# A change to a kernel

A Trainium2 kernel in raw Bass. Each change is traced through the code before it is run; then its result is given, and at the end why.

## The inputs

From the reference program:

~~~python
kernel_name = 'mk_adj_preln_d2_adj_r2_f3b90c'
~~~

The reference program's inputs, by name, type and shape:

~~~text
x: float32 [8192, 128]
adj: float32 [8192, 8192]
L0_gnn_weight: float32 [128, 128]
L0_gnn_att_weight: float32 [4, 64]
L1_gnn_W_msg: float32 [128, 128]
L1_gnn_b_msg: float32 [128]
L1_gnn_W_ih: float32 [384, 128]
L1_gnn_W_hh: float32 [384, 128]
L1_gnn_b_ih: float32 [384]
L1_gnn_b_hh: float32 [384]
~~~

## The kernel

This version passes the check below. Parts that the changes do not touch are left out, as marked.

~~~python
from contextlib import ExitStack
import numpy as np
import concourse.bass as bass
from concourse import mybir
F32 = mybir.dt.float32
BF16 = mybir.dt.bfloat16
I32 = mybir.dt.int32
ALU = mybir.AluOpType
ACT = mybir.ActivationFunctionType
AX = mybir.AxisListType
P = 128
N, D = 8192, 128
# ... lines 13 to 15 left out
G = 4
NG = T // G
# ... lines 18 to 22 left out
IBITS = 10
WORDS = 592
HALF = WORDS // 2
LAST = N - (BITS - 1) * WORDS
CUT = (0, BITS // 2 * WORDS, N)
PIECE = CUT[1]
SEG = [(0, HALF // 2), (HALF // 2, HALF)]
CAND = 4 * 8
LEVELS = 3
K = 16
KR = K - 2
NEI0 = (127 + IBITS) * WORDS
W_DMAS = 4
A_DMAS = 2 * H
B_DMAS = 7
XC = 16
HN = N // 2
E2 = 10
# ... lines 41 to 47 stand in the diff
def gat_gru_kernel(nc, x, adj, weight, att, W_msg, b_msg, W_ih, W_hh, b_ih, b_hh, out):
    ctx = ExitStack()
    with ctx:
        def sb(name, shape, dt=F32):
            return ctx.enter_context(nc.sbuf_tensor(name, shape, dt))
        def sem(name):
            return ctx.enter_context(nc.semaphore(name))
        wh_table = nc.dram_tensor("wh_table", [N, TW], F32, kind="Internal").ap()
        g_table = nc.dram_tensor("g_table", [N, D], F32, kind="Internal").ap()
        adj_values = adj.rearrange("i (j o) -> (i j) o", o=1)
# ... lines 58 to 64 left out
        idx2 = sb("idx2", [P, NG, E2], I32)
        val2 = sb("val2", [P, NG, E2])
        edge_row2 = sb("edge_row2", [P, NG, E2])
# ... lines 68 to 71 left out
        ones_f = sb("ones_f", [P, P])
        shift = sb("shift", [P, P])
        wrap = sb("wrap", [P, P])
        pid_low = sb("pid_low", [P, 1])
        ones1 = sb("ones1", [P, 1])
        pid = sb("pid", [P, 1])
# ... lines 78 to 80 left out
        tri = sb("tri", [P, P])
# ... lines 82 to 91 left out
        adj_in = sb("adj_in", [P, SLOTS, PIECE])
# ... lines 93 to 97 left out
        nbr = sb("nbr", [P, G, K])
        first2 = sb("first2", [P, G, 2])
        send = sb("send", [P, G, K])
# ... lines 101 to 109 left out
        logit_c = scr[:, 0:G * K * H].rearrange("p (g k h) -> p g k h", g=G, k=K)
        recv = sb("recv", [P, G, K])
# ... lines 112 to 115 left out
        checks = sb("checks", [P, 5, NG])
        over = sb("over", [P, 14])
        unsure = sb("unsure", [P, NG, E2])
        late = sb("late", [P, G, K])
        count = sb("count", [P, 3, G])
        total = sb("total", [P, G])
        spill = sb("spill", [P, 2, G])
        base2 = sb("base2", [P, 2, G + 1])
        off2 = sb("off2", [P, 2, 2, G])
        valid2 = sb("valid2", [P, 2, G + 1])
        send2 = sb("send2", [P, G, C2])
        dsend = sb("dsend", [P, G, C2])
        dsend_over = sb("dsend_over", [P, G - 1, C2])
        after_off = sb("after_off", [P, 2, 2 * G, P])
        place2 = sb("place2", [P, 2, G + 1])
        edge_j2 = sb("edge_j2", [P, E2])
        row_f2 = sb("row_f2", [P, E2])
        row_i2 = sb("row_i2", [P, E2], I32)
        val_idx2 = sb("val_idx2", [P, 2, E2], I32)
        over1 = sb("over1", [P, 1])
        empty = sb("empty", [P, 2 * T])
        over_f = sb("over_f", [1, 1])
        over_i = sb("over_i", [1, 1], I32)
        valid = sb("valid", [P, 2, G, K])
# ... lines 140 to 142 left out
        ownT = sb("ownT", [P, 2, G, P])
# ... lines 144 to 146 left out
        pen = sb("pen", [P, G, K])
# ... lines 148 to 168 left out
        sel2 = st0[:].rearrange("p t s -> p (t s)")[:, 0:E2 * K].rearrange("p (e k) -> p e k", e=E2)
        picked2 = st0[:].rearrange("p t s -> p (t s)")[:, E2 * K:2 * E2 * K].rearrange("p (e k) -> p e k", e=E2)
# ... lines 171 to 194 left out
        late_arena2 = after_off[:].rearrange("p h k r -> p (h k r)")
# ... lines 196 to 226 left out
        gen_u = adj_in[:, 3, 9 * P:10 * P]
        gen_out = adj_in[:, 3, 10 * P:11 * P]
        gen_cols = adj_in[:, 3, 11 * P:19 * P].rearrange("p (k i) -> p k i", k=2 * H)
        ps = ctx.enter_context(nc.psum_tensor("ps", [P, 8, 512], F32))
        ps_small = ps[:, 4, :]
        ps_off = ps_small[:, 0:G]
        ps_recv = ps_small[:, 16:16 + G * K].rearrange("p (g k) -> p g k", g=G)
        ps_pm = ps_small[:, 96:96 + G * 2 * H].rearrange("p (g k) -> p g k", g=G)
        ps_c = ps_small[:, 160:160 + G * KR * (H + 1)].rearrange("p (g k c) -> p g k c", g=G, k=KR)
# ... lines 236 to 248 stand in the diff
        w_in = sem("w_in")
        adj_sem = [sem(f"adj_in{i}") for i in range(SLOTS)]
        iota_done = sem("iota_done")
        const_done = sem("const_done")
        var_done = sem("var_done")
        sd_done = sem("sd_done")
        ln0_done = sem("ln0_done")
        wtr_done = sem("wtr_done")
        wtr_out = sem("wtr_out")
# ... lines 258 to 261 left out
        table_rows = sem("table_rows")
# ... lines 263 to 265 left out
        whbar_done = sem("whbar_done")
# ... lines 267 to 279 left out
        off2_mm = sem("off2_mm")
# ... lines 281 to 368 left out
        def unit(q, h):
            return q if h and q < PRE else (PRE + q if q < PRE else 2 * q + 1 - h)
        def group_of(n):
            return n if n < PRE else (n - PRE if n < 2 * PRE else n // 2)
        def turn_bank(q):
            return 4 if q in (4, 9) else 7
        def schedule(eng, body):
            for s in range(NG):
                do = "".join(k for n, k in enumerate("ctbg") if 0 <= s - n < NG)
                body(s, s % 2, do)
        with nc.Block() as block:
# ... lines 380 to 392 left out
            def _(pool):
# ... lines 394 to 416 left out
                def values(s):
                    pool.wait_ge(idx2_done, s + 1)
                    for k in range(E2):
# ... lines 420 to 424 left out
                def early_rows(q):
                    n = unit(q, 1)
                    for k in range(5):
                        nc.gpsimd.indirect_dma_start(
                            out=edges_in[:, n % RING2, k, :], out_offset=None, in_=g_table[0:HN, :],
                            in_offset=bass.IndirectOffsetOnAxis(ap=idx2[:, q, 5 + k:6 + k], axis=0),
                        ).then_inc(edges_landed[n % RING2], 16)
                for q in range(NG):
                    pool.wait_ge(table_rows, q + 1)
                    pool.dma_start(wh_rows[:, tiles(q * G), :], t_bufs[q % TBUFS]).then_inc(table_out[q % TBUFS], 16)
                for n in range(TBUFS):
                    pool.wait_ge(table_out[n], 16 * ((NG - 1 - n) // TBUFS + 1))
                rows(0)
                for s in range(1, NG - 1):
                    values(s - 1)
                    rows(s)
# ... lines 441 to 453 stand in the diff
                act.dma_start(wx[:, 0:D], weight).then_inc(w_in, 16)
                act.dma_start(w_raw[:, 0, :], W_msg).then_inc(w_in, 16)
                act.dma_start(w_raw[:, 1:4, :], W_ih.rearrange("(c p) d -> p c d", p=P)).then_inc(w_in, 16)
                act.dma_start(w_raw[:, 4:7, :], W_hh.rearrange("(c p) d -> p c d", p=P)).then_inc(w_in, 16)
                for c in range(1, T // XC, 2):
                    act.dma_start(x1[:, c * XC:(c + 1) * XC, :], x_rows[:, c * XC:(c + 1) * XC, :]).then_inc(x_in[c], 16)
                def deviation0(c):
                    act.wait_ge(var_done, c + 1)
                    nc.scalar.activation(sd0[:, c * XC:(c + 1) * XC], var0[:, c * XC:(c + 1) * XC], ACT.Sqrt, bias=epsc[:, 0:1]) \
# ... lines 463 to 469 left out
                def indicate(s, t, half):
# ... lines 471 to 476 left out
                    nc.scalar.activation(ind[:, t % 2, a:b], adj_in[:, slot, 0:b - a].bitcast(I32), ACT.Relu, bias=1.0, scale=-1.0,
                                         accum_out=empty[:, bass.ds(tile * 2 + half, 1)]).then_inc(ind_done, 1)
# ... lines 479 to 485 left out
                def h2_columns(s):
                    act.wait_ge(h2tr_mm, s + 1)
                    nc.scalar.copy(hT[:, 0], ps_tr).then_inc(h2T_done, 1)
                def message_out(s, par):
                    act.wait_ge(g_mm, s + 1)
                    if not isinstance(s, int) or s >= 2:
                        act.wait_ge(g_out[par], (s - par) * 8)
                    nc.scalar.copy(g_buf[:, par, :, 0:D], ps_tr).then_inc(g_copied, 1)
                    act.wait_ge(g_copied, s + 1)
                    act.dma_start(g_rows[:, tiles(s * G), :], g_buf[:, par, :, 0:D]).then_inc(g_out[par], 16)
                def spread(s):
                    act.wait_ge(pm_done, s + 1)
                    nc.scalar.copy(pm3[:, :, 0, :], pm[:])
                    nc.scalar.copy(pm3[:, :, 1, :], pm[:])
                    act.wait_ge(pm_mm, s + 1)
                    nc.scalar.copy(pm3[:, :, 2, :], ps_pm).then_inc(pm3_done, 1)
# ... lines 502 to 504 left out
                def exps(s):
                    act.wait_ge(lg_done, s + 1)
                    nc.scalar.activation(ex[:], lg[:], ACT.Exp).then_inc(ex_done, 1)
# ... lines 508 to 510 left out
                def normed(q):
                    if q >= 2:
                        act.wait_ge(turned2, q - 1)
                    for t in range(G):
                        ins = nc.scalar.activation(h2r[:, q % 2, t, :], x1[:, q * G + t, :], ACT.Relu,
                                                   bias=nmr1[:, q * G + t:q * G + t + 1], scale=rs1[:, q * G + t:q * G + t + 1])
                    ins.then_inc(h2r_done, 1)
# ... lines 518 to 522 left out
                def body(s, par, do):
# ... lines 524 to 546 left out
                    if "g" in do:
                        h2_columns(s - 3)
# ... lines 549 to 552 left out
                    if "g" in do:
                        message_out(s - 3, 1 - par)
                    if "c" in do:
                        scan(3, 0)
                    if "b" in do:
                        spread(s - 2)
                    if "c" in do:
                        scan(3, 1)
                    if "b" in do:
                        exps(s - 2)
                schedule(act, body)
                normed(0)
                normed(1)
# ... lines 566 to 591 stand in the diff
                message_out(NG - 1, (NG - 1) % 2)
            @block.tensor
            def _(pe):
                pe.wait_ge(const_done, 2)
                pe.wait_ge(w_in, W_DMAS * 16)
                nc.tensor.transpose(ps[:, 5, 0:P], wx[:, 0:D], ident[:]).then_inc(wtr_done, 1)
                for c in range(7):
                    ins = nc.tensor.transpose(ps[:, 6 + c // 4, (c % 4) * P:(c % 4 + 1) * P], w_raw[:, c, :], ident[:])
                ins.then_inc(wtr_done, 1)
                pe.wait_ge(att_in, A_DMAS * 16)
# ... lines 602 to 611 left out
                def project(q):
                    pe.wait_ge(hT_done, q + 1)
                    if q >= 1:
                        pe.wait_ge(table_rows, q)
# ... lines 616 to 619 left out
                def mean_row():
                    pe.wait_ge(hbar_done, 1)
                    pe.wait_ge(table_rows, NG)
# ... lines 623 to 650 left out
                def rest_logits(s, par, busy):
                    pe.wait_ge(crest_done, s + 1)
                    if busy:
                        pe.wait_ge(recv_done, s + 2)
                    for t in range(G):
                        ins = nc.tensor.matmul(ps_c[:, t].rearrange("p k c -> p (k c)"), ownT[:, par, t, :],
                                               cm_rest[:, t].rearrange("p k c -> p (k c)"), start=True, stop=True)
                    ins.then_inc(c_mm, 1)
                def list_places(s, busy):
# ... lines 660 to 662 left out
                    nc.tensor.matmul(ps_off, tri[:], rest[:], start=True, stop=True).then_inc(off_done, 1)
                def maxima(s, par):
                    pe.wait_ge(pm_done, s + 1)
                    for t in range(G):
                        ins = nc.tensor.matmul(ps_pm[:, t, :], own[:, par, t, :], pm[:, t, :], start=True, stop=True)
                    ins.then_inc(pm_mm, 1)
# ... lines 669 to 673 left out
                def aggregate(s, par):
                    pe.wait_ge(weighted, s + 1)
                    for t in range(G):
                        o = ps[:, 5 + t // 2, (t % 2) * TW:(t % 2 + 1) * TW]
                        nc.tensor.matmul(o, ident[:], rows_in[:, par, t, 0, :], start=True, stop=False)
                        nc.tensor.matmul(o, ident[:], rows_in[:, par, t, 1, :], start=False, stop=False)
                        ins = nc.tensor.matmul(o, ownT[:, par, t, :], rows_in[:, par, t, 2, :], start=False, stop=True)
                    ins.then_inc(agg_mm, 1)
                def message_columns(s):
                    pe.wait_ge(h2_done, s + 1)
                    if not isinstance(s, int) or s >= 1:
                        pe.wait_ge(g_copied, s)
                    for t in range(G):
                        ins = nc.tensor.transpose(ps_tr[:, t, :], h2[:, t, :], ident[:])
                    ins.then_inc(h2tr_mm, 1)
                def message_rows(s):
                    pe.wait_ge(h2T_done, s + 1)
                    for t in range(G):
                        ins = nc.tensor.matmul(ps_tr[:, t, :], hT[:, 0, t, :], wT[:, 0, :], start=True, stop=True)
# ... lines 693 to 722 stand in the diff
                    if "g" in do:
                        aggregate(s - 3, 1 - par)
                    if "c" in do:
                        pack(s, 0)
                    if "b" in do:
                        send_lists2(s - 2)
                    if "t" in do:
                        list_places(s - 1, "g" in do)
                    if "c" in do:
# ... lines 732 to 736 left out
                    if "g" in do:
                        message_rows(s - 3)
                    if "c" in do:
                        pack(s, 2)
                    if "b" in do:
                        rest_logits(s - 2, par, "t" in do)
                    if "t" in do:
                        places2(s - 1)
                    if "b" in do:
                        maxima(s - 2, par)
                    if "t" in do:
                        neighbours2(s - 1)
                    if "c" in do:
                        pack(s, 3)
                def turn2(q):
                    pe.wait_ge(h2r_done, q + 1)
                    if q == 0:
                        pe.wait_ge(seg_done, T)
                    if q >= 2:
                        pe.wait_ge(cols2_done, q - 1)
                    for t in range(G):
# ... lines 758 to 786 stand in the diff
                pe.wait_ge(over_done, 1)
                nc.tensor.transpose(ps[0:1, 3, 0:P], over1[:], ident[:]).then_inc(over_mm, 1)
            @block.vector
            def _(dve):
                V = nc.vector
                steps = [0]
                def link(ins):
                    steps[0] += 1
                    ins.then_inc(dve_step, 1)
                    dve.wait_ge(dve_step, steps[0])
# ... lines 797 to 815 left out
                V.tensor_copy(pid[:], pid_i[:])
# ... lines 817 to 821 left out
                for t in range(G):
                    V.tensor_scalar(iota1[:, t * P:(t + 1) * P], iota[:], float(t * P + 1), None, ALU.add)
                V.memset(ones_f[:], 1.0)
                V.memset(count[:], 0.0)
                V.memset(base2[:], -float(P))
                V.tensor_scalar(pid_low[:], pid[:], -float(P), None, ALU.add)
                V.tensor_scalar(pid1[:], pid[:], 1.0, None, ALU.add)
                V.tensor_scalar(ident[:], iota[:], pid[:, 0:1], None, ALU.is_equal)
                link(V.tensor_scalar(tri[:], iota[:], pid[:, 0:1], None, ALU.is_gt))
                V.tensor_scalar(shift[:], iota[:], pid1[:, 0:1], None, ALU.is_equal)
                V.tensor_scalar(wrap[:], iota1[:, 0:P], pid_low[:, 0:1], 2.0, ALU.subtract, ALU.is_equal)
                for b in range(BITS):
                    V.tensor_scalar(bit_w[:, b, :], ident[:], -float(1 << (b + IBITS)), None, ALU.mult)
                for t in range(G):
                    V.tensor_copy(send[:, t, K - 1:K], pid1[:])
                    ins = V.tensor_scalar(send2[:, t, C2 - 1:C2], pid1[:], float(t * P), None, ALU.add)
# ... lines 838 to 843 left out
                def variance0(c):
# ... lines 845 to 850 left out
                    V.tensor_tensor(half, st[:, :, 1], st[:, :, 4], ALU.subtract)
# ... lines 852 to 867 left out
                def table(q):
# ... lines 869 to 874 left out
                    V.tensor_copy(t_bufs[q % TBUFS].rearrange("p (b t) c -> p b t c", b=2), v[:, :, :, 0:TW]) \
                        .then_inc(table_rows, 1)
                def mean_row():
                    dve.wait_ge(hT_done, NG)
                    link(V.tensor_reduce(hbar[:], hsum[:], AX.X, ALU.add))
# ... lines 880 to 896 left out
                def woven(m):
# ... lines 898 to 908 left out
                    if m == 15:
                        dve.wait_ge(whbar_mm, 1)
                        V.tensor_copy(whbar[:], ps[:, 5, 0:D]).then_inc(whbar_done, 1)
# ... lines 912 to 918 left out
                def decode(s):
                    dve.wait_ge(seg_done, s * G + G)
                    link(V.tensor_scalar(cand_i[:], cand[:], 0.0, None, ALU.max))
                    V.tensor_scalar(word_i[:], cand_i[:], (1 << IBITS) - 1, None, ALU.bitwise_and)
                    link(V.tensor_scalar(bits_i[:], cand_i[:], ((1 << BITS) - 1) << IBITS, None, ALU.bitwise_and))
                    link(V.tensor_copy(bits[:], bits_i[:]))
                    for n in range(LEVELS):
                        V.tensor_scalar(top[:].bitcast(I32), bits[:].bitcast(I32), 0x7F800000, None, ALU.bitwise_and)
                        link(V.tensor_scalar(expo[:], bits[:].bitcast(I32), 23, None, ALU.logical_shift_right))
                        V.scalar_tensor_tensor(out=taken[:, :, n * CAND:(n + 1) * CAND], in0=expo[:], scalar=float(WORDS),
                                               in1=word_i[:], op0=ALU.mult, op1=ALU.add)
                        link(V.tensor_tensor(bits[:], bits[:], top[:], ALU.subtract))
                    V.tensor_reduce(checks[:, 0, bass.ds(s, 1)], bits[:].rearrange("p g c -> p (g c)"), AX.X, ALU.max)
                    link(V.tensor_reduce(checks[:, 1, bass.ds(s, 1)], cand[:].rearrange("p g (s e) -> p (g s) e", e=8)[:, :, 7],
                                         AX.X, ALU.max))
                def list_neighbours(s, par):
# ... lines 935 to 943 left out
                    V.tensor_scalar(valid[:, par], nbr[:], float(NEI0), None, ALU.is_ge)
                    V.tensor_scalar(send[:, :, 0:KR], nbr[:, :, 2:K], float(NEI0), 0.0, ALU.subtract, ALU.max)
                    link(V.tensor_scalar(first2[:], nbr[:, :, 0:2], float(NEI0), None, ALU.subtract))
                    V.tensor_reduce(checks[:, 2, bass.ds(s, 1)], nbr[:, :, K - 1], AX.X, ALU.max)
                    V.tensor_reduce(rest[:], valid[:, par, :, 2:K], AX.X, ALU.add).then_inc(rest_done, 1)
                def list_edges(s, par):
# ... lines 950 to 952 left out
                    V.tensor_reduce(checks[:, 3, bass.ds(s, 1)], list_end[:], AX.X, ALU.max)
# ... lines 954 to 956 left out
                    for t in range(G):
                        ins = V.scalar_tensor_tensor(out=own[:, par, t, :], in0=iota[:], scalar=list_end[:, t:t + 1],
                                                     in1=below[:, t, :], op0=ALU.is_lt, op1=ALU.subtract)
                    ins.then_inc(own_done, 1)
                def edge_indices(s, par):
                    dve.wait_ge(recv_done, s + 1)
                    V.tensor_scalar(valid3[:, par, :, 2], recv[:, :, K - 1], 0.0, None, ALU.is_gt)
                    V.tensor_copy(valid3[:, par, :, 0:2], valid[:, par, :, 0:2])
                    link(V.tensor_scalar(place[:], recv[:, :, KR], -1.0, pid[:, 0:1], ALU.mult, ALU.add))
                    link(V.tensor_tensor(sel[:, par], iota[:, 0:KR].unsqueeze(1).to_broadcast([P, G, KR]),
                                         place[:].unsqueeze(2).to_broadcast([P, G, KR]), ALU.is_equal))
                    link(V.tensor_tensor(picked[:], sel[:, par], recv[:, :, 0:KR], ALU.mult))
                    V.tensor_copy(idx[:, :, 0:2], first2[:])
# ... lines 970 to 975 stand in the diff
                def child_logits(s, par):
                    dve.wait_ge(gathered[par], (s - par) * (3 * G * 8) + 3 * G * 16)
                    mask = valid3[:, par]
                    V.tensor_tensor(cm[:, :, :, 0:H], rows_in[:, par, :, :, D:TW],
                                    mask.unsqueeze(3).to_broadcast([P, G, 3, H]), ALU.mult)
                    link(V.tensor_copy(cm[:, :, :, H], mask))
                    V.tensor_tensor(cm_rest[:], sel[:, par].unsqueeze(3).to_broadcast([P, G, KR, H + 1]),
                                    cm[:, :, 2, :].unsqueeze(2).to_broadcast([P, G, KR, H + 1]), ALU.mult) \
                        .then_inc(crest_done, 1)
                def row_maximum(s, par):
                    dve.wait_ge(c_mm, s + 1)
                    V.tensor_scalar(pen[:, :, 0:2], valid3[:, par, :, 0:2], -1.0, BIG, ALU.add, ALU.mult)
                    link(V.tensor_scalar(pen[:, :, 2:K], ps_c[:, :, :, H], -1.0, BIG, ALU.add, ALU.mult))
                    V.tensor_tensor(logit_c[:, :, 0:2, :], cm[:, :, 0:2, 0:H],
                                    pen[:, :, 0:2].unsqueeze(3).to_broadcast([P, G, 2, H]), ALU.add)
                    link(V.tensor_tensor(logit_c[:, :, 2:K, :], ps_c[:, :, :, 0:H],
                                         pen[:, :, 2:K].unsqueeze(3).to_broadcast([P, G, KR, H]), ALU.add))
                    V.tensor_copy(pm[:, :, 0:H], parent[:, tiles(s * G), :])
                    link(V.tensor_reduce(cmax[:], logit_c[:].rearrange("p g k h -> p g h k"), AX.X, ALU.max))
                    link(V.tensor_tensor(smax[:], cmax[:], pm[:, :, 0:H], ALU.add))
                    V.scalar_tensor_tensor(out=pm[:, :, H:2 * H], in0=smax[:], scalar=ALPHA, in1=smax[:],
                                           op0=ALU.mult, op1=ALU.max).then_inc(pm_done, 1)
                def edge_logits(s, par):
                    dve.wait_ge(pm3_done, s + 1)
                    lgv = lg[:].rearrange("p (g k) h -> p g k h", g=G)
                    link(V.tensor_tensor(lgv, rows_in[:, par, :, :, D:TW], pm3[:, :, :, 0:H], ALU.add))
                    link(V.scalar_tensor_tensor(out=lg2[:], in0=lg[:], scalar=ALPHA, in1=lg[:], op0=ALU.mult, op1=ALU.max))
                    link(V.tensor_tensor(lgv, lg2[:].rearrange("p (g k) h -> p g k h", g=G), pm3[:, :, :, H:2 * H], ALU.subtract))
                    V.tensor_scalar(lg[:], lg[:], 0.0, None, ALU.min).then_inc(lg_done, 1)
                def weigh(s, par):
                    dve.wait_ge(ex_done, s + 1)
                    r = rows_in[:, par].rearrange("p g k c -> p (g k) c")
                    link(V.tensor_tensor(r[:, :, D:TW], ex[:],
                                         valid3[:, par].rearrange("p g k -> p (g k)").unsqueeze(2).to_broadcast([P, 3 * G, H]), ALU.mult))
                    rf = r[:, :, 0:D].rearrange("p e (h f) -> p e h f", h=H)
                    V.tensor_tensor(rf, rf, r[:, :, D:TW].unsqueeze(3).to_broadcast([P, 3 * G, H, F]), ALU.mult) \
                        .then_inc(weighted, 1)
# ... lines 1013 to 1036 left out
                    link(V.reciprocal(rs1[:, tiles(s * G)], sd[:]))
                    V.scalar_tensor_tensor(out=nmr1[:, tiles(s * G)], in0=mv[:, :, 0], scalar=-1.0, in1=rs1[:, tiles(s * G)], op0=ALU.mult, op1=ALU.mult) \
                        .then_inc(ln2_done, 1)
                def halves(a):
                    return a.rearrange("p (h g) -> p h g", h=2)
                def count2(s, par):
                    link(V.tensor_scalar(late[:], nbr[:], float(NEI0 + HN), None, ALU.is_ge))
                    V.tensor_reduce(total[:], valid[:, par], AX.X, ALU.add)
                    link(V.tensor_reduce(count[:, 1, :], late[:], AX.X, ALU.add))
                    V.tensor_tensor(count[:, 2, :], total[:], count[:, 1, :], ALU.subtract).then_inc(counted2, 1)
# ... lines 1047 to 1055 stand in the diff
                    V.tensor_scalar(valid2[:, :, G], base2[:, :, G], pid_low[:, 0:1], None, ALU.is_gt)
                    V.tensor_reduce(checks[:, 4, s:s + 1], base2[:, :, G], AX.X, ALU.max)
                    V.scalar_tensor_tensor(out=off2[:, :, 1, :], in0=off2[:, :, 0, :], scalar=float(P), in1=base2[:, :, 0:G], op0=ALU.max, op1=ALU.add)
                    V.tensor_tensor(send2[:, :, K + 2:K + 4].rearrange("p g h -> p h g"), send2[:, :, K:K + 2].rearrange("p g h -> p h g"),
                                    base2[:, :, 0:G], ALU.add).then_inc(send2_done, 1)
                def differences2(s):
# ... lines 1062 to 1082 stand in the diff
                    V.tensor_copy(idx2[:, s, :], edge_j2[:])
                    link(V.tensor_scalar(row_i2[:], row_f2[:], -1.0, None, ALU.add))
                    link(V.tensor_scalar(row_i2[:], row_i2[:], int(np.log2(N)), None, ALU.logical_shift_left))
                    if s >= 2:
                        dve.wait_ge(values_in[s % 2], 16 * E2 * (s // 2))
                    V.tensor_tensor(val_idx2[:, s % 2, :], row_i2[:], idx2[:, s, :], ALU.bitwise_or).then_inc(idx2_done, 1)
                    V.memset(unsure[:, s, :], 0.0).then_inc(list2_read, 1)
                def body(s, par, do):
                    early = isinstance(s, int) and s < 2
                    if "g" in do:
                        weigh(s - 3, 1 - par)
# ... lines 1094 to 1112 left out
                    if "t" in do:
                        list_edges(s - 1, 1 - par)
                        count2(s - 1, 1 - par)
                    if "c" in do:
                        search(s, 1)
                    if "b" in do:
                        child_logits(s - 2, par)
                    if early:
                        woven(s * 2 * G + 4)
# ... lines 1122 to 1127 stand in the diff
                    if "t" in do:
                        differences2(s - 1)
                    if "c" in do:
                        search(s, 2)
                    if early:
                        woven(s * 2 * G + 6)
                        woven(s * 2 * G + 7)
                    if "b" in do:
                        edge_logits(s - 2, par)
# ... lines 1137 to 1177 stand in the diff
                link(V.tensor_reduce(over_f[:], ps[0:1, 3, 0:P], AX.X, ALU.max))
                link(V.tensor_copy(over_i[:], over_f[:]))
                restart()
        with nc.Block() as block:
            @block.sync
            def _(sp):
                general = sp.value_load(over_i[0:1, 0:1], min_val=0, max_val=1)
                with sp.If(general > 0):
                    sp.wait_ge(gen_bias_clear, 1)
# ... lines 1187 to 1210 left out
            def _(pool):
# ... lines 1212 to 1214 left out
                with pool.Else():
# ... lines 1216 to 1227 left out
                    for q in range(NG):
                        if q >= PRE:
# ... lines 1230 to 1232 left out
            def _(dve):
                V = nc.vector
                steps = [0]
                def link(ins):
                    steps[0] += 1
                    ins.then_inc(dve_step, 1)
                    dve.wait_ge(dve_step, steps[0])
# ... lines 1240 to 1247 left out
                with dve.If(general > 0):
# ... lines 1249 to 1256 left out
                    link(V.tensor_tensor(b_part[:], b_all[:], b_hi[:], ALU.subtract))
                    link(V.tensor_copy(b_lo[:], b_part[:]))
                    link(V.tensor_copy(b_rows[32:64, :], b_lo[32:64, :]))
                    link(V.tensor_tensor(b_part[:], b_part[:], b_lo[:], ALU.subtract))
# ... lines 1261 to 1264 left out
                    with dve.Fori(0, T) as i:
# ... lines 1266 to 1270 left out
                        with dve.Fori(0, T) as b:
                            stage(b)
                            dve.wait_ge(turned, i * (2 * T) + b + 1)
                            link(V.tensor_scalar(gen_mask, ps[:, 0, 0:P], 0.0, None, ALU.is_gt))
# ... lines 1275 to 1280 left out
                        V.memset(over[:], 0.0).then_inc(max_step, 1)
                        dve.wait_ge(max_mm, i + 1)
                        link(V.tensor_reduce(cmax[:, 0, :], ps[:, 1, :].rearrange("p (h j) -> p h j", h=H), AX.X, ALU.max))
# ... lines 1284 to 1288 left out
                        V.memset(over[:], 0.0).then_inc(cols_done, 1)
# ... lines 1290 to 1293 left out
                        with dve.Fori(0, T) as b:
                            stage(b)
                            dve.wait_ge(turned, i * (2 * T) + b + (T + 1))
                            link(V.tensor_scalar(gen_mask, ps[:, 0, 0:P], 0.0, None, ALU.is_gt))
# ... lines 1298 to 1301 left out
                            link(V.tensor_tensor(gen_lg, gen_lg, gen_pm[:, H:2 * H, :], ALU.subtract))
# ... lines 1303 to 1324 left out
                    with dve.Fori(0, T) as i:
# ... lines 1326 to 1336 left out
                        link(V.memset(over[:], 0.0))
                        V.memset(over[:], 0.0).then_inc(gen_sum, 1)
# ... lines 1339 to 1343 left out
                        link(V.tensor_tensor(gen_u, gen_h, gen_n, ALU.subtract))
# ... lines 1345 to 1353 left out
                with dve.Else():
                    def prepare(q):
                        if q >= 2:
                            dve.wait_ge(agg2_mm, q - 1)
                        for h in (1, 0):
                            w = own2[:, q % 2, h]
                            for t in range(G):
                                k = 5 * h + t
                                V.tensor_scalar(w[:, t, :], iota1[:, t * P:(t + 1) * P], edge_row2[:, q, k:k + 1], val2[:, q, k:k + 1],
                                                ALU.is_equal, ALU.mult)
                            k = 5 * h + G
                            ins = V.tensor_scalar(w[:, G:2 * G, :].rearrange("p k r -> p (k r)"), iota1[:], edge_row2[:, q, k:k + 1],
# ... lines 1366 to 1382 left out
                    def mix(q):
                        dve.wait_ge(n_done, q + 1)
                        V.tensor_tensor(dT, h2T[:, q, :], nT, ALU.subtract).then_inc(diff_done, 1)
# ... lines 1386 to 1403 left out
            def _(act):
# ... lines 1405 to 1436 left out
                with act.Else():
                    def normed(q):
                        act.wait_ge(turned2, q - 1)
                        for t in range(G):
                            ins = nc.scalar.activation(h2r[:, q % 2, t, :], x1[:, q * G + t, :], ACT.Relu,
                                                       bias=nmr1[:, q * G + t:q * G + t + 1], scale=rs1[:, q * G + t:q * G + t + 1])
                        ins.then_inc(h2r_done, 1)
# ... lines 1444 to 1451 left out
                    def body(q):
# ... lines 1453 to 1466 left out
                        if NF < q + 5 < NG:
                            normed(q + 5)
# ... lines 1469 to 1471 left out
                    normed(NF)
# ... lines 1473 to 1604 left out
~~~

## The check

Each version is built for the chip and then run in the instruction-level simulator with its race detector on. The run must end, and the outputs must be finite and agree with the reference within bounds. A version can fail by a data race, a semaphore race, a deadlock, NaN or inf, wrong values, a read of memory that it has not written, or a refusal by the build. The simulator fills memory that was never written with NaN and refuses most reads of bytes that still belong to an earlier tile.

## Change 1, to the kernel above

~~~diff
--- before.py
+++ after.py
@@ -41,7 +41,7 @@
 C2 = K + 5
 TBUFS = 6
 RING2 = 17
-PRE = 5
+PRE = 3
 NF = 6
 TW = D + H
 assert WORDS <= 1 << IBITS and BITS + IBITS <= 24 and WORDS == 2 * HALF and 0 < LAST <= WORDS
@@ -236,13 +236,19 @@
         ps_tr = ps[:, 7, :].rearrange("p (g d) -> p g d", g=G)
         R0 = 2 * (TW + H)
         O0 = R0 + E2 * C2
-        ps_list2 = ps[:, 5, R0:R0 + E2 * C2].rearrange("p (e c) -> p e c", e=E2)
-        ps_main2 = ps[:, 5, R0 + K:R0 + K + 2 * (5 * C2 + 1)].rearrange("p (h y) -> p h y", h=2)[:, :, 0:G * C2] \
-            .rearrange("p h (k c) -> p h k c", k=G)[:, :, :, 0]
-        ps_off2 = ps[:, 5, O0:O0 + 2 * G]
-        ps_tot2 = ps[:, 5, O0 + 2 * G:O0 + 4 * G]
-        ps_shift = ps[:, 6, R0:R0 + G * C2]
-        ps_wrap = ps[:, 6, R0 + G * C2:R0 + (2 * G - 1) * C2]
+        def ps_list2(s):
+            return ps[:, 1 if s >= NG - 2 else 5, R0:R0 + E2 * C2].rearrange("p (e c) -> p e c", e=E2)
+        def ps_main2(s):
+            return ps[:, 1 if s >= NG - 2 else 5, R0 + K:R0 + K + 2 * (5 * C2 + 1)].rearrange("p (h y) -> p h y", h=2)[:, :, 0:G * C2] \
+                .rearrange("p h (k c) -> p h k c", k=G)[:, :, :, 0]
+        def ps_off2(s):
+            return ps[:, 0 if s == NG - 1 else 5, O0:O0 + 2 * G]
+        def ps_tot2(s):
+            return ps[:, 0 if s == NG - 1 else 5, O0 + 2 * G:O0 + 4 * G]
+        def ps_shift(s):
+            return ps[:, 0 if s == NG - 1 else 6, R0:R0 + G * C2]
+        def ps_wrap(s):
+            return ps[:, 0 if s == NG - 1 else 6, R0 + G * C2:R0 + (2 * G - 1) * C2]
         x_in = [sem(f"x_in{i}") for i in range(T // XC)]
         b_in = sem("b_in")
         att_in = sem("att_in")
@@ -441,13 +447,12 @@
                 for par in range(2):
                     pool.wait_ge(g_out[par], 16 * (NG // 4))
                 pool.wait_ge(ind_done, 2 * T - 3)
-                for q in range(2):
-                    early_rows(q)
+                early_rows(0)
                 rows(NG - 1)
                 values(NG - 2)
-                early_rows(2)
+                early_rows(1)
                 values(NG - 1)
-                for q in range(3, PRE):
+                for q in range(2, PRE):
                     early_rows(q)
             @block.scalar
             def _(act):
@@ -566,26 +571,26 @@
                 columns(0)
                 columns(1)
                 received(NG - 1)
+                spread(NG - 2)
+                exps(NG - 2)
                 deviation(NG - 3)
                 h2_rows(NG - 3)
                 h2_columns(NG - 3)
-                spread(NG - 2)
                 message_out(NG - 3, (NG - 3) % 2)
-                exps(NG - 2)
                 normed(2)
                 normed(3)
                 columns(2)
                 columns(3)
+                normed(4)
+                normed(5)
                 deviation(NG - 2)
                 h2_rows(NG - 2)
-                h2_columns(NG - 2)
-                message_out(NG - 2, (NG - 2) % 2)
                 spread(NG - 1)
                 exps(NG - 1)
-                normed(4)
-                normed(5)
+                h2_columns(NG - 2)
                 columns(4)
                 columns(5)
+                message_out(NG - 2, (NG - 2) % 2)
                 deviation(NG - 1)
                 h2_rows(NG - 1)
                 h2_columns(NG - 1)
@@ -693,30 +698,31 @@
                     ins.then_inc(g_mm, 1)
                 def places2(s):
                     pe.wait_ge(counted2, s + 1)
-                    if s >= 1:
+                    if s == 0:
+                        pe.wait_ge(table_rows, NG - 1)
+                    elif s < NG - 1:
                         pe.wait_ge(list2_read, s)
-                    else:
-                        pe.wait_ge(table_rows, NG - 1)
                     both = count[:, 1:3, :].rearrange("p h g -> p (h g)")
-                    nc.tensor.matmul(ps_off2, tri[:], both, start=True, stop=True)
-                    nc.tensor.matmul(ps_tot2, ones_f[:], both, start=True, stop=True).then_inc(off2_mm, 1)
+                    nc.tensor.matmul(ps_off2(s), tri[:], both, start=True, stop=True)
+                    nc.tensor.matmul(ps_tot2(s), ones_f[:], both, start=True, stop=True).then_inc(off2_mm, 1)
                 def neighbours2(s):
                     pe.wait_ge(send2_done, s + 1)
-                    nc.tensor.matmul(ps_shift, shift[:], send2[:].rearrange("p g c -> p (g c)"), start=True, stop=True)
-                    nc.tensor.matmul(ps_wrap, wrap[:], send2[:, 0:G - 1, :].rearrange("p g c -> p (g c)"), start=True, stop=True) \
+                    nc.tensor.matmul(ps_shift(s), shift[:], send2[:].rearrange("p g c -> p (g c)"), start=True, stop=True)
+                    nc.tensor.matmul(ps_wrap(s), wrap[:], send2[:, 0:G - 1, :].rearrange("p g c -> p (g c)"), start=True, stop=True) \
                         .then_inc(shift_mm, 1)
                 def send_lists2(s):
                     pe.wait_ge(after_done, s + 1)
                     if s >= 1:
                         pe.wait_ge(list2_read, s)
+                    if s == 0:
+                        pe.wait_ge(whbar_done, 1)
+                    elif s < NG - 2:
                         pe.wait_ge(var2_done, s)
-                    else:
-                        pe.wait_ge(whbar_done, 1)
                     for h in range(2):
                         for t in range(G):
-                            nc.tensor.matmul(ps_list2[:, h * 5 + t, :], after_off[:, h, t, :], dsend[:, t, :], start=True, stop=True)
+                            nc.tensor.matmul(ps_list2(s)[:, h * 5 + t, :], after_off[:, h, t, :], dsend[:, t, :], start=True, stop=True)
                         for t in range(G):
-                            ins = nc.tensor.matmul(ps_list2[:, h * 5 + G, :], after_off[:, h, G + t, :],
+                            ins = nc.tensor.matmul(ps_list2(s)[:, h * 5 + G, :], after_off[:, h, G + t, :],
                                                    dsend_over[:, t - 1, :] if t else dsend[:, 0, :], start=(t == 0), stop=(t == G - 1))
                     ins.then_inc(list2_mm, 1)
                 def body(s, par, do):
@@ -758,29 +764,29 @@
                         ins = nc.tensor.transpose(ps[:, 2 + q % 2, t * D:(t + 1) * D], h2r[:, q % 2, t, :], ident[:])
                     ins.then_inc(turned2, 1)
                 schedule(pe, body)
-                aggregate(NG - 3, (NG - 3) % 2)
                 turn2(0)
                 turn2(1)
                 list_places(NG - 1, True)
                 send_lists(NG - 1, (NG - 1) % 2)
                 rest_logits(NG - 2, (NG - 2) % 2, True)
+                aggregate(NG - 3, (NG - 3) % 2)
+                maxima(NG - 2, (NG - 2) % 2)
+                send_lists2(NG - 2)
                 message_columns(NG - 3)
-                maxima(NG - 2, (NG - 2) % 2)
+                places2(NG - 1)
+                aggregate(NG - 2, (NG - 2) % 2)
                 message_rows(NG - 3)
-                send_lists2(NG - 2)
-                places2(NG - 1)
                 neighbours2(NG - 1)
-                aggregate(NG - 2, (NG - 2) % 2)
                 turn2(2)
                 turn2(3)
+                rest_logits(NG - 1, (NG - 1) % 2, False)
+                send_lists2(NG - 1)
+                maxima(NG - 1, (NG - 1) % 2)
                 message_columns(NG - 2)
-                message_rows(NG - 2)
-                send_lists2(NG - 1)
-                rest_logits(NG - 1, (NG - 1) % 2, False)
-                maxima(NG - 1, (NG - 1) % 2)
-                aggregate(NG - 1, (NG - 1) % 2)
                 turn2(4)
                 turn2(5)
+                aggregate(NG - 1, (NG - 1) % 2)
+                message_rows(NG - 2)
                 message_columns(NG - 1)
                 message_rows(NG - 1)
                 pe.wait_ge(cols2_done, NF)
@@ -970,6 +976,7 @@
                     link(V.tensor_reduce(edge_j[:], picked[:], AX.X, ALU.add))
                     V.scalar_tensor_tensor(out=idx[:, :, 2], in0=valid3[:, par, :, 2], scalar=-1.0, in1=edge_j[:], op0=ALU.add, op1=ALU.add) \
                         .then_inc(idx_done, 1)
+                def edge_columns(s, par):
                     for t in range(G):
                         ins = V.tensor_scalar(ownT[:, par, t, :], iota1[:, 0:P], recv[:, t, K - 1:K], None, ALU.is_equal)
                     link(ins)
@@ -1047,9 +1054,9 @@
                     V.tensor_scalar(send2[:, :, 0:K], nbr[:], float(NEI0), 0.0, ALU.subtract, ALU.max)
                 def offsets2(s):
                     dve.wait_ge(off2_mm, s + 1)
-                    V.tensor_copy(off2[:, :, 0, :], halves(ps_off2))
-                    V.tensor_scalar(valid2[:, :, 0:G], halves(ps_tot2), pid[:, 0:1], None, ALU.is_gt)
-                    link(V.tensor_scalar(spill[:], halves(ps_tot2), -float(P), 0.0, ALU.add, ALU.max))
+                    V.tensor_copy(off2[:, :, 0, :], halves(ps_off2(s)))
+                    V.tensor_scalar(valid2[:, :, 0:G], halves(ps_tot2(s)), pid[:, 0:1], None, ALU.is_gt)
+                    link(V.tensor_scalar(spill[:], halves(ps_tot2(s)), -float(P), 0.0, ALU.add, ALU.max))
                     V.tensor_tensor(send2[:, :, K:K + 2].rearrange("p g h -> p h g"), off2[:, :, 0, :], count[:, 0:2, :], ALU.subtract)
                     for n in range(G):
                         link(V.tensor_tensor(base2[:, :, n + 1], base2[:, :, n], spill[:, :, n], ALU.add))
@@ -1062,21 +1069,21 @@
                     dve.wait_ge(shift_mm, s + 1)
                     if s >= 1:
                         dve.wait_ge(list2_mm, s)
-                    link(V.tensor_tensor(dsend[:], send2[:], ps_shift.rearrange("p (g c) -> p g c", g=G), ALU.subtract))
-                    V.tensor_tensor(dsend_over[:], dsend[:, 1:G, :], ps_wrap.rearrange("p (g c) -> p g c", g=G - 1), ALU.subtract)
+                    link(V.tensor_tensor(dsend[:], send2[:], ps_shift(s).rearrange("p (g c) -> p g c", g=G), ALU.subtract))
+                    V.tensor_tensor(dsend_over[:], dsend[:, 1:G, :], ps_wrap(s).rearrange("p (g c) -> p g c", g=G - 1), ALU.subtract)
                     for h in range(2):
                         ins = V.tensor_tensor(after_off[:, h], iota[:].unsqueeze(1).to_broadcast([P, 2 * G, P]),
                                               off2[:, h].rearrange("p k g -> p (k g)").unsqueeze(2).to_broadcast([P, 2 * G, P]), ALU.is_ge)
                     ins.then_inc(after_done, 1)
                 def edges2(s):
                     dve.wait_ge(list2_mm, s + 1)
-                    V.tensor_scalar(place2[:, :, 0:G], ps_main2, -1.0, pid[:, 0:1], ALU.mult, ALU.add)
+                    V.tensor_scalar(place2[:, :, 0:G], ps_main2(s), -1.0, pid[:, 0:1], ALU.mult, ALU.add)
                     for h in range(2):
-                        V.tensor_scalar(place2[:, h, G:G + 1], ps_list2[:, h * 5 + G, K + 2 + h:K + 3 + h], -1.0, pid[:, 0:1], ALU.mult, ALU.add)
-                    link(V.tensor_tensor(edge_row2[:, s, :], ps_list2[:, :, C2 - 1], valid2[:].rearrange("p h k -> p (h k)"), ALU.mult))
+                        V.tensor_scalar(place2[:, h, G:G + 1], ps_list2(s)[:, h * 5 + G, K + 2 + h:K + 3 + h], -1.0, pid[:, 0:1], ALU.mult, ALU.add)
+                    link(V.tensor_tensor(edge_row2[:, s, :], ps_list2(s)[:, :, C2 - 1], valid2[:].rearrange("p h k -> p (h k)"), ALU.mult))
                     link(V.tensor_tensor(sel2, iota[:, 0:K].unsqueeze(1).to_broadcast([P, E2, K]),
                                          place2[:].rearrange("p h k -> p (h k)").unsqueeze(2).to_broadcast([P, E2, K]), ALU.is_equal))
-                    link(V.tensor_tensor(picked2, sel2, ps_list2[:, :, 0:K], ALU.mult))
+                    link(V.tensor_tensor(picked2, sel2, ps_list2(s)[:, :, 0:K], ALU.mult))
                     V.scalar_tensor_tensor(out=row_f2[:], in0=valid2[:].rearrange("p h k -> p (h k)"), scalar=float(s * G * P),
                                            in1=edge_row2[:, s, :], op0=ALU.mult, op1=ALU.add)
                     link(V.tensor_reduce(edge_j2[:], picked2, AX.X, ALU.add))
@@ -1122,6 +1129,7 @@
                         woven(s * 2 * G + 5)
                     if "t" in do:
                         edge_indices(s - 1, 1 - par)
+                        edge_columns(s - 1, 1 - par)
                         offsets2(s - 1)
                     if "b" in do:
                         row_maximum(s - 2, par)
@@ -1137,41 +1145,42 @@
                     if steps[0]:
                         restart()
                 schedule(dve, body)
-                weigh(NG - 3, (NG - 3) % 2)
                 search(NG - 1, 3)
                 decode(NG - 1)
                 list_neighbours(NG - 1, (NG - 1) % 2)
                 child_logits(NG - 2, (NG - 2) % 2)
                 list_edges(NG - 1, (NG - 1) % 2)
+                weigh(NG - 3, (NG - 3) % 2)
+                edge_indices(NG - 1, (NG - 1) % 2)
+                row_maximum(NG - 2, (NG - 2) % 2)
                 add_first(NG - 3)
-                edge_indices(NG - 1, (NG - 1) % 2)
+                edge_columns(NG - 1, (NG - 1) % 2)
+                edge_logits(NG - 2, (NG - 2) % 2)
                 finish_norm(NG - 3)
-                row_maximum(NG - 2, (NG - 2) % 2)
+                weigh(NG - 2, (NG - 2) % 2)
+                count2(NG - 1, (NG - 1) % 2)
                 edges2(NG - 2)
-                count2(NG - 1, (NG - 1) % 2)
-                edge_logits(NG - 2, (NG - 2) % 2)
                 offsets2(NG - 1)
+                child_logits(NG - 1, (NG - 1) % 2)
                 differences2(NG - 1)
-                weigh(NG - 2, (NG - 2) % 2)
                 add_first(NG - 2)
+                row_maximum(NG - 1, (NG - 1) % 2)
                 finish_norm(NG - 2)
-                child_logits(NG - 1, (NG - 1) % 2)
-                row_maximum(NG - 1, (NG - 1) % 2)
                 edges2(NG - 1)
                 edge_logits(NG - 1, (NG - 1) % 2)
                 weigh(NG - 1, (NG - 1) % 2)
+                V.tensor_reduce(over[:, 5:6], empty[:], AX.X, ALU.max)
+                link(V.tensor_reduce(over[:, 0:5], checks[:], AX.X, ALU.max))
+                for n, bound in enumerate((0.5, float(1 << IBITS), float(NEI0), P + 0.5, 0.5, PIECE + 0.5)):
+                    V.tensor_scalar(over[:, 7 + n:8 + n], over[:, n:n + 1], bound, None, ALU.is_ge)
+                link(V.tensor_scalar(unsure[:], edge_row2[:], 0.5, None, ALU.is_ge))
                 add_first(NG - 1)
                 finish_norm(NG - 1)
                 for par in range(2):
                     dve.wait_ge(values_in[par], 16 * E2 * (NG // 2))
-                link(V.tensor_scalar(unsure[:], edge_row2[:], 0.5, None, ALU.is_ge))
                 link(V.tensor_tensor(val2[:], val2[:], unsure[:], ALU.mult))
                 link(V.scalar_tensor_tensor(out=unsure[:], in0=val2[:], scalar=0.0, in1=unsure[:], op0=ALU.is_gt, op1=ALU.subtract))
-                V.tensor_reduce(over[:, 6:7], unsure[:].rearrange("p q e -> p (q e)"), AX.X, ALU.min)
-                V.tensor_reduce(over[:, 5:6], empty[:], AX.X, ALU.max)
-                link(V.tensor_reduce(over[:, 0:5], checks[:], AX.X, ALU.max))
-                for n, bound in enumerate((0.5, float(1 << IBITS), float(NEI0), P + 0.5, 0.5, PIECE + 0.5)):
-                    V.tensor_scalar(over[:, 7 + n:8 + n], over[:, n:n + 1], bound, None, ALU.is_ge)
+                link(V.tensor_reduce(over[:, 6:7], unsure[:].rearrange("p q e -> p (q e)"), AX.X, ALU.min))
                 link(V.tensor_scalar(over[:, 13:14], over[:, 6:7], -0.5, None, ALU.is_le))
                 V.tensor_reduce(over1[:], over[:, 7:14], AX.X, ALU.max).then_inc(over_done, 1)
                 dve.wait_ge(over_mm, 1)
~~~

### Trace

1. The diff in order.
- `PRE` 5→3: `unit`, `group_of`, the early gathers into `edges_in`, semaphores `edges_landed`.
- `ps_list2`, `ps_main2`, `ps_off2`, `ps_tot2`, `ps_shift`, `ps_wrap` become functions of `s`: list2 is in bank 1 for s=14,15; off2/tot2/shift/wrap are in bank 0 for s=15; otherwise banks 5 and 6.
- Pool tail: fewer early gathers, reordered.
- ACT tail: `spread`/`exps` earlier, `normed(4,5)` and `columns(4,5)` earlier.
- PE: waits in `places2` and `send_lists2` dropped for the last groups; tail reordered.
- DVE: `edge_columns` (writes `ownT`) split off `edge_indices`; tail reordered; overflow checks moved ahead of `add_first(15)`.

2. Sizes. G·P=512 rows per group, so NG=16 and T=64. The printed `scan`/`spread` shapes make D=128 with H heads; ps_tr and the bank-5 layout fit the passing code. Offsets R0 and O0 are unchanged. In bank 0, shift and wrap occupy R0 to R0+147 and off2/tot2 occupy R0+210 to R0+226, so they are disjoint. In bank 1 only list2 stands. Each matmul output stays in one bank, as the Trainium skill's PSUM page requires.

3. Are banks 0 and 1 free when first reused? `pack`/`search` used low banks in the scan (lines left out). `turn2(0)` holds PE with `pe.wait_ge(seg_done, T)`, and it stands before `send_lists2(14)` and `places2(15)`. All scan reads are finished by then. `turn2` itself uses banks 2 and 3. Closed.

4. `places2(15)` no longer waits `list2_read`. Its target is bank 0, which `edges2(14)` (bank 1) never reads. The `count` operand is guarded by `counted2` 16. `neighbours2(15)` now writes the bank that `offsets2(15)` reads, where before they were banks 5 and 6. It waits `send2_done` 16, which `offsets2(15)` raises after its reads of off2 and tot2. No bank collision. `differences2(15)` waits `shift_mm` 16; PE writes bank 0 no more in this block.

5. `send_lists2(14)` drops `var2_done`, which protected banks 5/6 from `add_first`. Bank 1 is not read there. `send_lists2(15)` overwrites bank 1 after `list2_read` ≥15, i.e. after `edges2(14)`. For s≤13 both waits remain (s=0 keeps `whbar_done`). Its group of accumulating matmuls runs consecutively, so no other `start=True` lands inside it.

6. Banks 5/6 with the aggregates. `aggregate(13)` waits `weighted` 14. DVE after `weigh(13)` runs `edge_indices(15)` and `row_maximum(14)` (bank 4), then `add_first(13)`, which reads the aggregate. `aggregate(14)` waits 15; DVE after `weigh(14)` reads bank 1 (`edges2(14)`) and bank 0 (`offsets2`, `differences2`) before `add_first(14)`. `aggregate(15)` waits 16, and `add_first(14)` precedes `weigh(15)`. The new banks are exactly what makes this order safe.

7. `list_places(15)` writes bank 4 before `aggregate(13)`; formerly that aggregate's wait implied that ACT had finished reading `ps_pm` in `spread(13)`. Is that order lost? `turn2(0)` waits `h2r_done` 1, raised by `normed(0)`, which stands after `schedule(act, body)` and so after `spread(13)` and `exps(13)`. The skill's PSUM page calls the ScalarE queue strict FIFO, and `exps(13)` itself needs `lg_done` 14, for which DVE waited `pm3_done` 14. Closed without the omitted lines 660–662.

8. Later bank 4 uses: `rest_logits(14)` waits `recv_done` 16. `maxima(14)` waits `pm_done` 15, after the `ps_c` reads. `rest_logits(15)` with False waits `crest_done` 16; `child_logits(15)` follows `weigh(14)`, which waited `ex_done` 15, so `spread(14)` has read `ps_pm`.

9. SBUF reuse.
- `ownT[:,1]`: `edge_columns(15)` comes after `add_first(13)`, which waits for `aggregate(13)`; its readers for group 15 wait `crest_done` 16 or later.
- `valid3[:,1]`: `weigh(13)` reads it in a linked op before `edge_indices(15)` writes it.
- `pm`: `row_maximum(14)` follows `weigh(13)`'s `ex_done` 14, which covers `spread(13)` and `maxima(13)`; 15 follows `weigh(14)` likewise.
- `lg`, `ex`, `pm3`: the same chain.
- `valid2`: `edges2(14)` precedes `offsets2(15)`.
- `after_off`, `dsend`: `differences2(15)` waits `list2_mm` 15.
- `count`, `send2`: `offsets2(14)` and `differences2(14)` waited for their PE readers in the scheduled body.
- `hT`: `h2_columns(14)` follows `message_out(13)`, which waited `g_mm` 14.
- `h2`: `h2_rows(14)` follows `h2_columns(13)`, which waited `h2tr_mm` 14.
- `h2r[:,0]`: `normed(4)` waits `turned2` 3.

10. Deadlock walk.
- DVE reaches `list_edges(15)` and `weigh(13)`; PE completes `turn2(0,1)`, lists, `rest_logits(14)`, `aggregate(13)`.
- `row_maximum(14)` releases `maxima(14)`, then `spread(14)`, `edge_logits(14)`, `exps(14)`.
- ACT then serves `deviation(13)`, `finish_norm(13)` and `h2_rows(13)`. PE has passed `send_lists2(14)`, which needs only `after_done` 15 and `list2_read` 14, and runs `message_columns(13)`.
- `weigh(14)`, `count2(15)` release `places2(15)` and `aggregate(14)`. `message_rows(13)`, `neighbours2(15)` follow `h2_columns(13)` and `offsets2(15)`.
- `message_out(13)`, `normed(2,3)`, `turn2(2,3)`, `columns(2,3)` and `normed(4,5)` (`turned2` 3, 4) proceed.
- `rest_logits(15)`, `send_lists2(15)`, then `row_maximum(15)` and `maxima(15)`; `add_first(14)`/`finish_norm(14)` serve `h2_rows(14)` before `spread(15)`.
- `message_columns(14)`, `turn2(4,5)` (`cols2_done` 3, 4) run; `exps(15)` feeds `weigh(15)`. ACT reaches `columns(4,5)`, PE `aggregate(15)` and `message_rows(14)`, and `message_out(14)` precedes `h2_rows(15)`. No cycle. `ps_tr` is guarded by `g_copied` and `h2T_done` at each turn.

11. Pool and `PRE`=3. Units: (0..2, h=1)→0..2, (0..2, h=0)→3..5, q=3→6 and 7. `group_of(3)`=0, `group_of(6)`=3, so numbering is a bijection. In the second block the h=1 gather starts at `q >= PRE`, i.e. 3. Early slots 0..2 are a subset of those previously used. Early indices belong to q≤2, long written. `rows(15)` needs `idx_done` 16, available before any DVE wait on `gathered`. Its omitted wait on `rows_in` reuse is unaltered, and `aggregate(13)` does not depend on it.

12. The check tail. `checks` is complete after `offsets2(15)`; `empty` was filled during the scan. `edge_row2` is linked in `edges2(15)`. `over[:, 6:7]` now has its own link before its reader; columns 7–12 and 13 precede `over1`. The memsets of `unsure` precede the `is_ge` write, with linked steps between. Values stay equal.

13. Not visible: aliases of `scr`, `st0`, and `add_first`'s temporaries; `edge_logits(14)` now lies between `add_first(13)` and `finish_norm(13)`. The printed `finish_norm` lines use `mv`, `sd`, `rs1`, none of which `edge_logits` names.

14. Nothing printed breaks. The riskiest new access is the list work in banks 0 and 1, closed by `pe.wait_ge(seg_done, T)` and `list2_read`. The forecast is a pass, with residual risk in unseen aliases.

Verdict before the run: it passes the check (chance of passing: 82 in 100).

### Result

The version passed the check.

## Why change 1 passed

A near version failed with a data race:

~~~text
RaceCondition: Single-core race (core 0)
WRITE(ownT) without proper synchronization with prior op READ(ownT) which is PE instruction #2809, but this WRITE is only synchronized with PE instructions through #2802.
Prior Instruction I-5680 :  PE Matmult out=[dt.float32@ps_set+2560:[[4096, 128], [1, 132]]] in=[dt.float32@rows_in_set+1848:[[3168, 128], [1, 132]], dt.float32@ownT_set+512:[[1024, 128], [1, 128]]] start_tensor_calc=False stop_tensor_calc=True tile_size=(128, 128) tile_position=(0, 0) 
[cut]
~~~

From that version to this one:

~~~diff
--- before.py
+++ after.py
@@ -977,4 +977,5 @@
                     V.scalar_tensor_tensor(out=idx[:, :, 2], in0=valid3[:, par, :, 2], scalar=-1.0, in1=edge_j[:], op0=ALU.add, op1=ALU.add) \
                         .then_inc(idx_done, 1)
+                def edge_columns(s, par):
                     for t in range(G):
                         ins = V.tensor_scalar(ownT[:, par, t, :], iota1[:, 0:P], recv[:, t, K - 1:K], None, ALU.is_equal)
@@ -1129,4 +1130,5 @@
                     if "t" in do:
                         edge_indices(s - 1, 1 - par)
+                        edge_columns(s - 1, 1 - par)
                         offsets2(s - 1)
                     if "b" in do:
@@ -1153,4 +1155,5 @@
                 row_maximum(NG - 2, (NG - 2) % 2)
                 add_first(NG - 3)
+                edge_columns(NG - 1, (NG - 1) % 2)
                 edge_logits(NG - 2, (NG - 2) % 2)
                 finish_norm(NG - 3)
~~~

The place most likely to break is the second half of `ownT`: group 15 overwrites what `aggregate(13)` still reads. Before the change, `add_first(NG - 3)` stood ahead of `edge_indices(NG - 1, ...)`, which then held the `ownT` write. The change moves `edge_indices` ahead of `add_first`. The split keeps only the write behind it: `edge_columns(NG - 1, (NG - 1) % 2)` follows `add_first(NG - 3)`. That call must wait for the aggregate it consumes; its wait is in left-out lines.

In the near version the write sat inside the early `edge_indices`. The message names `ownT_set+512` (parity 1, t = 0), `rows_in_set+1848` (1584 + 2·132) and `ps_set+2560` (bank 5): the third matmul of an `aggregate`, likely that of group 13. The counts fit: if `recv_done` covers PE through #2802, likely the end of `send_lists(15)`, four `rest_logits(14)` matmuls make 2803 to 2806, and #2809 is the third of `aggregate(13)`. `weigh(13)` only releases that aggregate.

The rule comes from the message: a write must be synchronized with the earlier read. The Trainium skill agrees that engines run in parallel and synchronize only through semaphores. In the scheduled body the two calls stay adjacent, as before.

On a chip. No chip run of this version is shown, and a pass in the simulator leaves that open.

The trace in hindsight. The forecast was right. Step 9 decided it: "`edge_columns(15)` comes after `add_first(13)`".

Step 11 is false in "available before any DVE wait on `gathered`": `child_logits(14)` waits `gathered[par]` before `edge_indices(15)` raises `idx_done`; only `child_logits(15)` needs `rows(15)`. Step 10 says "ACT then serves" `finish_norm(13)`; that call stands in the DVE tail. Step 2 takes D=128 from "The printed `scan`/`spread` shapes"; the body of `scan` is not printed, `spread` names no D, and the line `N, D = 8192, 128` gives it.

Step 11 also rests on left-out lines of `rows`: `idx_done` 16 now precedes `add_first(13)`, so the `rows_in` overwrite needs its own order after `aggregate(13)`. Step 3 (who raises `seg_done`), step 8 (who raises `recv_done`) and step 9 (`add_first`'s wait) lean on omitted lines too. The pass settles these and step 13's alias doubts for the simulator only.

To carry over. When a tail reorder moves a producer ahead of the call that waits for another engine's reader, check each buffer that producer writes against its own last reader, which for a parity-indexed buffer is the same-parity reader two groups back; split off a write that still needs the old order, or give it a wait of its own.
